# Rescheduling the attention, prep and FFN slots of the pre-LN attention/MoE kernel, with the transposed-attention copy moved from ScalarE to VectorE

A Trainium2 kernel in raw Bass, reviewed for correctness before it was run.

## The reference

~~~python
import numpy as np
import jax
import jax.numpy as jnp
def _softmax(x, axis=-1):
    return jax.nn.softmax(x, axis=axis)
def _gelu(x):
    return jax.nn.gelu(x, approximate=True)
def _silu(x):
    return jax.nn.silu(x)
def _sigmoid(x):
    return jax.nn.sigmoid(x)
def _layernorm(x, axis=-1, eps=1e-05):
    m = jnp.mean(x, axis=axis, keepdims=True)
    v = jnp.var(x, axis=axis, keepdims=True)
    return (x - m) / jnp.sqrt(v + eps)
def _scatter_add(tgt, idx, src, axis=0):
    return tgt.at[idx].add(src)
def _segment_sum(src, seg, n):
    return jax.ops.segment_sum(src, seg, n)
kernel_name = 'mk_seq_preln_d1_jaxref_r8_666251'
def setup_inputs(seed: int=0):
    np.random.seed(seed)
    _w = jnp.asarray
    def _L0_attn_setup():
        import jax, jax.numpy as jnp
        import numpy as np
        B, S, E = (4, 256, 128)
        H, KVH = (16, 4)
        D = E // H
        QL, KVL = (64, 32)
        ROPE_BASE = 10000.0
        def _rope(x):
            d = x.shape[-1]
            inv_freq = 1.0 / ROPE_BASE ** (jnp.arange(0, d, 2, dtype=jnp.float32) / d)
            t = jnp.arange(x.shape[1], dtype=jnp.float32)
            freqs = jnp.outer(t, inv_freq)
            cos = jnp.cos(freqs)[None, :, None, :].astype(x.dtype)
            sin = jnp.sin(freqs)[None, :, None, :].astype(x.dtype)
            x1, x2 = (x[..., ::2], x[..., 1::2])
            r1 = x1 * cos - x2 * sin
            r2 = x1 * sin + x2 * cos
            return jnp.stack([r1, r2], axis=-1).reshape(x.shape)
        key = jax.random.key(seed)
        ks = jax.random.split(key, 7)
        s = 0.02
        return {'x': jax.random.normal(ks[0], (B, S, E), dtype=jnp.float32), 'Wqa': jax.random.normal(ks[1], (E, QL), dtype=jnp.float32) * s, 'Wqb': jax.random.normal(ks[2], (QL, E), dtype=jnp.float32) * s, 'Wkva': jax.random.normal(ks[3], (E, KVL), dtype=jnp.float32) * s, 'Wkvb': jax.random.normal(ks[4], (KVL, KVH * D * 2), dtype=jnp.float32) * s, 'Wout': jax.random.normal(ks[5], (E, E), dtype=jnp.float32) * s, 'bout': jax.random.normal(ks[6], (E,), dtype=jnp.float32) * s}
    _L0_attn_in = _L0_attn_setup()
    def _L0_ffn_setup():
        import jax, jax.numpy as jnp
        import numpy as np
        B, S, D_MODEL, D_FF, E, R, TOP_K = (4, 256, 128, 512, 8, 16, 2)
        key = jax.random.key(seed)
        ks = jax.random.split(key, 9)
        sd = 1.0 / np.sqrt(D_MODEL)
        return {'hidden_states': jax.random.normal(ks[0], (B, S, D_MODEL), jnp.float32), 'wi': jax.random.normal(ks[1], (D_FF, D_MODEL), jnp.float32) * sd, 'bi': jax.random.normal(ks[2], (D_FF,), jnp.float32) * 0.01, 'wo': jax.random.normal(ks[3], (D_MODEL, D_FF), jnp.float32) * (1.0 / np.sqrt(D_FF)), 'bo': jax.random.normal(ks[4], (D_MODEL,), jnp.float32) * 0.01, 'lora_A': jax.random.normal(ks[5], (E, R, D_MODEL), jnp.float32) * sd, 'lora_B': jax.random.normal(ks[6], (E, D_FF, R), jnp.float32) * 0.02, 'gate_w': jax.random.normal(ks[7], (E, D_MODEL), jnp.float32) * sd, 'gate_b': jax.random.normal(ks[8], (E,), jnp.float32) * 0.01}
    _L0_ffn_in = _L0_ffn_setup()
    _d = {'L0_attn_x': _L0_attn_in['x'], 'L0_attn_Wqa': _L0_attn_in['Wqa'], 'L0_attn_Wqb': _L0_attn_in['Wqb'], 'L0_attn_Wkva': _L0_attn_in['Wkva'], 'L0_attn_Wkvb': _L0_attn_in['Wkvb'], 'L0_attn_Wout': _L0_attn_in['Wout'], 'L0_attn_bout': _L0_attn_in['bout'], 'L0_ffn_wi': _L0_ffn_in['wi'], 'L0_ffn_bi': _L0_ffn_in['bi'], 'L0_ffn_wo': _L0_ffn_in['wo'], 'L0_ffn_bo': _L0_ffn_in['bo'], 'L0_ffn_lora_A': _L0_ffn_in['lora_A'], 'L0_ffn_lora_B': _L0_ffn_in['lora_B'], 'L0_ffn_gate_w': _L0_ffn_in['gate_w'], 'L0_ffn_gate_b': _L0_ffn_in['gate_b']}
    _x0 = _d['L0_attn_x']
    _d['L0_attn_x'] = jax.random.normal(jax.random.fold_in(jax.random.key(seed), 1), (4, 512, 128), dtype=_x0.dtype)
    del _x0
    return _d
def reference(L0_attn_x, L0_attn_Wqa, L0_attn_Wqb, L0_attn_Wkva, L0_attn_Wkvb, L0_attn_Wout, L0_attn_bout, L0_ffn_wi, L0_ffn_bi, L0_ffn_wo, L0_ffn_bo, L0_ffn_lora_A, L0_ffn_lora_B, L0_ffn_gate_w, L0_ffn_gate_b):
    def _L0_attn_ref(x, Wqa, Wqb, Wkva, Wkvb, Wout, bout):
        import jax, jax.numpy as jnp
        import numpy as np
        B, S, E = (4, 256, 128)
        H, KVH = (16, 4)
        D = E // H
        QL, KVL = (64, 32)
        ROPE_BASE = 10000.0
        def _rope(x):
            d = x.shape[-1]
            inv_freq = 1.0 / ROPE_BASE ** (jnp.arange(0, d, 2, dtype=jnp.float32) / d)
            t = jnp.arange(x.shape[1], dtype=jnp.float32)
            freqs = jnp.outer(t, inv_freq)
            cos = jnp.cos(freqs)[None, :, None, :].astype(x.dtype)
            sin = jnp.sin(freqs)[None, :, None, :].astype(x.dtype)
            x1, x2 = (x[..., ::2], x[..., 1::2])
            r1 = x1 * cos - x2 * sin
            r2 = x1 * sin + x2 * cos
            return jnp.stack([r1, r2], axis=-1).reshape(x.shape)
        b, s, _ = x.shape
        scale = D ** (-0.5)
        q = (x @ Wqa @ Wqb).reshape(b, s, H, D)
        kv = (x @ Wkva @ Wkvb).reshape(b, s, KVH, D, 2)
        k, v = (kv[..., 0], kv[..., 1])
        q = _rope(q)
        k = _rope(k)
        g = H // KVH
        k = jnp.repeat(k, g, axis=2)
        v = jnp.repeat(v, g, axis=2)
        scores = jnp.einsum('bqhd,bkhd->bhqk', q, k) * scale
        causal = jnp.triu(jnp.ones((s, s), dtype=bool), k=1)
        scores = jnp.where(causal[None, None], -jnp.inf, scores)
        w = jax.nn.softmax(scores, axis=-1)
        out = jnp.einsum('bhqk,bkhd->bqhd', w, v).reshape(b, s, E)
        return out @ Wout + bout
    def _L0_ffn_ref(hidden_states, wi, bi, wo, bo, lora_A, lora_B, gate_w, gate_b):
        import jax, jax.numpy as jnp
        import numpy as np
        B, S, D_MODEL, D_FF, E, R, TOP_K = (4, 256, 128, 512, 8, 16, 2)
        logits = jnp.einsum('bsd,ed->bse', hidden_states, gate_w) + gate_b
        scores = jax.nn.softmax(logits, axis=-1)
        top_v, top_i = jax.lax.top_k(scores, TOP_K)
        val_sum = top_v.sum(axis=-1)
        out = jnp.zeros_like(hidden_states)
        for e in range(E):
            count = (top_i == e).sum(axis=-1).astype(hidden_states.dtype)
            gate = count * val_sum
            inter = jnp.einsum('bsd,fd->bsf', hidden_states, wi) + bi + jnp.einsum('bsr,fr->bsf', jnp.einsum('bsd,rd->bsr', hidden_states, lora_A[e]), lora_B[e])
            h = jax.nn.relu(inter)
            expert_out = jnp.einsum('bsf,df->bsd', h, wo) + bo
            out = out + gate[..., None] * expert_out
        return out
    x = L0_attn_x
    x = x + _L0_attn_ref(_layernorm(x, axis=-1), L0_attn_Wqa, L0_attn_Wqb, L0_attn_Wkva, L0_attn_Wkvb, L0_attn_Wout, L0_attn_bout)
    x = x + _L0_ffn_ref(_layernorm(x, axis=-1), L0_ffn_wi, L0_ffn_bi, L0_ffn_wo, L0_ffn_bo, L0_ffn_lora_A, L0_ffn_lora_B, L0_ffn_gate_w, L0_ffn_gate_b)
    return x
_drawn_inputs = setup_inputs
def setup_inputs(seed=0):
    import zlib
    import numpy as np
    out = dict(_drawn_inputs(seed))
    spreads = {}
    factors = {'L0_attn_Wqa': 8.0,
     'L0_attn_Wqb': 8.0,
     'L0_attn_Wkva': 8.0,
     'L0_attn_Wkvb': 8.0,
     'L0_attn_Wout': 8.0,
     'L0_ffn_bi': 8.0,
     'L0_ffn_bo': 6.452,
     'L0_ffn_gate_b': 29.636,
     'L0_attn_bout': 5.313}
    for name, (base, spread) in spreads.items():
        noise = np.random.default_rng([zlib.crc32(name.encode()), seed]).standard_normal(out[name].shape)
        drawn = base * np.exp(spread * noise) if base else spread * noise
        out[name] = jnp.asarray(drawn.astype(out[name].dtype))
    for name, factor in factors.items():
        out[name] = (out[name] * factor).astype(out[name].dtype)
    return out
~~~

## The kernel before

This version passed the check below.

Parts that the change does not touch are left out, as marked.

~~~python
from contextlib import ExitStack
import concourse.bass as bass
from concourse import mybir
ALU = mybir.AluOpType
ACT = mybir.ActivationFunctionType
AX = mybir.AxisListType
F32 = mybir.dt.float32
BF16 = mybir.dt.bfloat16
P = 128
LN_EPS = 1e-5
MASKED = -1e30
SLOTS = 8
MAX_ROW = 48
NPOS = 11
MAX_UNITS = 11
EXP_UNITS = 10
MAX_LEAD = 6
FIRST_AT = [(2, 2), (2, 6), (2, 8), (3, 0)]
RELU_AT = [(2, 3), (2, 7), (2, 9), (3, 0)]
SECOND_AT = [(2, 5), (2, 9), (3, 1), (3, 2)]
HIDDEN_AT = [(2, 6), (2, 10), (3, 2), (3, 3)]
DOWN_AT = [(3, 4), (3, 5), (3, 6), (3, 7)]
SETUP_IDENT = 3
SETUP = 9
def max_at(n, g, p):
    if p < MAX_UNITS - MAX_LEAD:
        return n + 1, (g + 1) % 4, p + MAX_LEAD
    return n + 2, (g + 2) % 4, p - (MAX_UNITS - MAX_LEAD)
def max_place(k):
    if k == 0:
        return 0, 0, 4, P
    if k < 3:
        return 1, 2 * (k - 1), 2, 2 * P
    if k < 7:
        return 2, k - 3, 1, 3 * P
    return 3, k - 7, 1, 4 * P
def exp_place(k):
    if k < 4:
        return [(k, 0, 0)]
    if k < 8:
        return [(k - 4, 1, 0), (k - 4, 3, 3 * P)]
    return [(2 * (k - 8), 2, 0), (2 * (k - 8) + 1, 2, 2 * P)]
def bass_preln_attention_moe_lora(nc: bass.Bass, x, w_q, w_kv, w_big, rows, tables, y):
    B, _, T, E = x.shape
    S = T * P
    D = 8
    H = E // D
    G = 4
    HG = H // G
    HK = H + G
    QL = w_q.shape[0]
    KVL = w_kv.shape[0]
    NE = 8
    R = P // NE
    FC = 4
    QKV = (HK + G) * D
    SCALE = float(D) ** -0.5
    assert S == 512 and E == P and HG == 4 and T == 4
    with ExitStack() as ctx:
        def sb(name, shape, dt=F32):
            return ctx.enter_context(nc.sbuf_tensor(name, shape, dt))
        def sem(name):
            return ctx.enter_context(nc.semaphore(name))
# ... lines 64 to 115 left out
        x_bias = sb("x_bias", [P, T, E])
        att_t = sb("att_t", [P, S])
        x1 = sb("x1", [P, T, E])
        st2 = sb("st2", [P, T, 6])
# ... lines 120 to 147 left out
        max_ps = ctx.enter_context(nc.psum_tensor("max_ps", [P, 2, S], F32))
        sc_ps = ctx.enter_context(nc.psum_tensor("sc_ps", [P, 2, S], F32))
        pv_ps = ctx.enter_context(nc.psum_tensor("pv_ps", [P, S], F32))
        a_ps = ctx.enter_context(nc.psum_tensor("a_ps", [P, S], F32))
        f_ps = ctx.enter_context(nc.psum_tensor("f_ps", [P, 2, S], F32))
# ... lines 153 to 167 left out
        a_full = sem("a_full")
        f_full = [sem("f_full0"), sem("f_full1")]
        passed = sem("passed")
        x1_done = sem("x1_done")
# ... lines 172 to 193 left out
        bias_added = sem("bias_added")
        att_t_done = sem("att_t_done")
        stats2 = sem("stats2")
        rstd2_done = sem("rstd2_done")
# ... lines 198 to 218 left out
        HEAD_START = [(stats2, 1), (hid_done, FC), (ffn_done, 1), (y_done, 1), (y_out, 16)]
        block = ctx.enter_context(nc.Block())
        def a_jobs(first, last):
            jobs = []
            for g in range(G):
                if not (last and g >= 2):
                    jobs += [("q_t", g), ("k_t", g)]
                if g > 0 and not (last and g == 3):
                    jobs.append(("max_t", g))
                if not (first and g == 0):
                    jobs.append(("out_t", g))
                if g == 0:
                    jobs.append(("max_t", g))
            return jobs
        PRO_JOBS = [("q_t", 0), ("k_t", 0), ("q_t", 1), ("k_t", 1), ("max_t", 0)]
        def a_index(b, name, g=0):
            if isinstance(b, int) and b < 0:
                return PRO_JOBS.index((name, g))
            if isinstance(b, int) and b == B:
                return (len(PRO_JOBS) + len(a_jobs(True, False)) + (B - 2) * len(a_jobs(False, False))
                        + len(a_jobs(False, True)))
            first, last = isinstance(b, int) and b == 0, isinstance(b, int) and b == B - 1
            k = a_jobs(first, last).index((name, g))
            if first:
                return len(PRO_JOBS) + k
            return (b - 1) * len(a_jobs(False, False)) + (len(PRO_JOBS) + len(a_jobs(True, False)) + k)
        def a_previous(b, name, g=0):
# ... lines 246 to 254 left out
            if k == 0:
                return a_reader("out_t", 4 * b - 2) if not isinstance(b, int) or b else a_reader("max_t", 0)
            before, at = jobs[k - 1]
            return a_reader(before, 4 * b + at + {"q_t": 2, "k_t": 2, "out_t": -1, "max_t": 1}[before])
        def a_reader(name, group):
            return {"q_t": qt_done, "k_t": kt_done, "out_t": att_done, "max_t": maxt_done}[name], group + 1
        F_PREP = [["xn1_t", "qkv1"], ["qkv0"]]
        F_FFN = [["x1", "xn2_t", "logit", "u1_t", "c0", "c0+", "c2", "c2+"],
                 ["att_t", "u", "ud_t", "c1", "c1+", "c3", "c3+", "ffn"]]
        def f_bank(name):
            return 0 if name in F_PREP[0] + F_FFN[0] else 1
        def f_use(b, name):
            bank = f_bank(name)
            if name in F_PREP[bank]:
                ffns = 0 if isinstance(b, int) and b < 2 else b - 2
                preps, k = b, F_PREP[bank].index(name)
            else:
                ffns, k = b, F_FFN[bank].index(name)
                preps = min(b + 3, B) if isinstance(b, int) else b + 3
            return bank, len(F_FFN[bank]) * ffns + (len(F_PREP[bank]) * preps + k)
        def f_previous(b, name):
# ... lines 276 to 291 left out
        def f_reader(b, name):
# ... lines 293 to 296 left out
            return {"xn1_t": (xn1t_done, b + 1), "qkv0": (raw_done, 2 * b + 1), "qkv1": (raw_done, 2 * b + 2),
                    "att_t": (att_t_done, b + 1), "x1": (x1_done, b + 1), "xn2_t": (xn2t_done, b + 1),
                    "u": (u_done, 2 * b + 2), "logit": (logit_read, b + 1), "u1_t": (ut_done, 2 * b + 1),
                    "ud_t": (ut_done, 2 * b + 2), "ffn": (ffn_done, b + 2)}[name]
# ... lines 301 to 320 left out
        def _(sp):
# ... lines 322 to 338 left out
            def store(b):
                sp.wait_ge(y_done, b + 2)
                sp.dma_start(y[b], y_sb[:, :, :]).then_inc(y_out, 16)
            def step(b, first=False, last=False, load=True):
                for g in range(G):
                    if g == 1:
# ... lines 345 to 347 left out
                    if not (last and g == 3):
                        max_rows(4 * b + g + 1, (g + 1) % G)
                    if g == 3 and not first:
                        store(b - 1)
            load_x(1)
            max_rows(0, 0)
            step(0, first=True)
            with sp.Fori(1, B - 2) as b:
                step(b)
# ... lines 357 to 361 left out
        def _(pool):
# ... lines 363 to 391 left out
            def rstd1_of(b):
                rstd(stats1, b + 1, mv1, ve1, rstd1, c_pool, 2 * b if not isinstance(b, int) or b else 1, rstd1_done)
            def rotate_products(b):
                pool.wait_ge(raw_done, 2 * b + 2)
# ... lines 396 to 416 left out
            def clear_later_keys(n, g, k):
# ... lines 418 to 421 left out
                if col is None:
                    v = pr[:, u0:u1_, :].rearrange("p u (i q) -> p (u i) q", i=2)[:, :, 0:P]
                else:
                    v = pr[:, u0:u1_, col:col + P]
                nc.gpsimd.affine_select(out=v, in_=v, compare_op=ALU.is_ge, fill=0.0, base=0,
# ... lines 427 to 434 left out
            def rstd2_of(b):
                rstd(stats2, b + 2, mv2, ve2, rstd2, c_pool2, b + 1, rstd2_done)
            def step(b, first=False, last=False):
                for g in range(G):
                    n = 4 * b + g
                    if g == 0 and not last:
                        rstd1_of(b + 1)
                    if g == 1 and not first:
                        rstd2_of(b - 1)
                    if g == 1 and not last:
                        rotate_sums(b + 1)
                    clear_later_keys(n, g, 0)
                    if g == 0 and not first:
                        values(b, 3, 4)
                        add_out_bias(b - 1)
# ... lines 450 to 462 left out
            values(0, 3, 4)
            step(0, first=True)
            with pool.Fori(1, B - 1) as b:
                step(b)
# ... lines 467 to 470 left out
        def _(act):
            def a_read(b, name, g=0):
                act.wait_ge(a_full, a_index(b, name, g) + 1)
            def raw_copy(b, j):
                bank, k = f_use(b, f"qkv{j}")
                act.wait_ge(f_full[bank], k + 1)
                if j == 0:
                    wait_from(act, rope_done, b)
                    wait_from(act, v_done, 2 * b)
                nc.scalar.activation(raw[:, 2 * j:2 * j + 2, :],
                                     f_ps[:, bank, 0:2 * QKV].rearrange("p (t c) -> p t c", t=2), ACT.Copy)\
                  .then_inc(raw_done, 1)
            def k_t_copy(n, step, slot, g):
                a_read(step, "k_t", slot)
                wait_from(act, sc_full, EXP_UNITS * (n - 3))
                nc.scalar.activation(k_t[0:64, g, 0, :], a_bf[0:64, 0:S], ACT.Copy)
                nc.scalar.activation(k_t[64:P, g, 1, :], a_bf[64:P, 0:S], ACT.Copy).then_inc(kt_done, 1)
            def max_t_copy(n, step, slot):
                a_read(step, "max_t", slot)
                wait_from(act, max_rows_in, 32 * n)
                nc.scalar.activation(max_t[:, :, :], a_bf[0:6, :].rearrange("p (a q) -> p a q", a=2), ACT.Copy)\
                  .then_inc(maxt_done, 1)
            def exp_unit(n, g, k):
                if k == 0:
                    wait_from(act, pv_full, n - 1)
                act.wait_ge(sc_full, EXP_UNITS * n + k + 1)
                nc.scalar.activation(probs[:, g % 2, k, :], sc_ps[:, k % 2, :], ACT.Exp, scale=SCALE)\
                  .then_inc(exp_done, 1)
            def o_copy(n):
                act.wait_ge(pv_full, n + 1)
                wait_from(act, att_done, n)
                nc.scalar.activation(o_sb[:, :], pv_ps[:, :], ACT.Copy).then_inc(o_copied, 1)
            def f_copy(b, name, out, ready):
                bank, k = f_use(b, name)
                act.wait_ge(f_full[bank], k + 1)
                nc.scalar.activation(out[:, :], f_ps[:, bank, :], ACT.Copy).then_inc(ready, 1)
            def router_exp(b):
                act.wait_ge(logit_done, b + 1)
                nc.scalar.activation(ex[:, :, :], logit[:, :, :], ACT.Exp).then_inc(ex_done, 1)
            def relu(b, c):
                bank, k = f_use(b, f"c{c}")
                act.wait_ge(f_full[bank], k + 1)
                act.wait_ge(hid_done, FC * (b + 1))
                nc.scalar.activation(relu1[:, c, :], f_ps[:, bank, :], ACT.Relu, bias=bi[:, c:c + 1])\
                  .then_inc(relu_done, 1)
            def ffn_task(b, g, p):
                if (g, p) == (0, 9):
                    f_copy(b, "att_t", att_t, att_t_done)
                if (g, p) == (1, 4):
                    f_copy(b, "xn2_t", xn2_t, xn2t_done)
                if (g, p) == (1, 7):
                    router_exp(b)
                if (g, p) == (2, 1):
                    f_copy(b, "u1_t", u1_t, ut_done)
                if (g, p) == (2, 4):
                    f_copy(b, "ud_t", ud_t, ut_done)
                if (g, p) in RELU_AT:
                    relu(b, RELU_AT.index((g, p)))
            def step(b, first=False, last=False):
                for g in range(G):
                    n = 4 * b + g
                    for p in range(NPOS):
                        if p == (7 if g else 9) and not (last and g == 3):
                            max_t_copy(n + 1, b, g)
                        if p < EXP_UNITS:
                            exp_unit(n, g, p)
                        if p == 3 and not (last and g >= 2):
                            k_t_copy(n + 2, b, g, (g + 2) % G)
                        if g == 0 and p == 5 and not last:
                            f_copy(b + 1, "xn1_t", xn1_t, xn1t_done)
                        if p == 4 and not (first and g == 0):
                            o_copy(n - 1)
                        if g == 0 and not last:
                            if p == 7:
                                raw_copy(b + 1, 0)
                            if p == 8:
                                raw_copy(b + 1, 1)
                        if not first:
                            ffn_task(b - 1, g, p)
            act.wait_ge(wqkv_ps, 1)
            nc.scalar.activation(wqkv[:, :], max_ps[:, 0, 0:QKV], ACT.Copy).then_inc(wqkv_done, 1)
            f_copy(0, "xn1_t", xn1_t, xn1t_done)
            raw_copy(0, 0)
            raw_copy(0, 1)
            act.wait_ge(cleared, 1)
            k_t_copy(0, -1, 0, 0)
            k_t_copy(1, -1, 1, 1)
            max_t_copy(0, -1, 0)
            act.wait_ge(big_in, 32)
            step(0, first=True)
            with act.Fori(1, B - 1) as b:
                step(b)
            step(B - 1, last=True)
            o_copy(4 * B - 1)
            for g in range(G):
                for p in range(NPOS):
                    ffn_task(B - 1, g, p)
        @block.vector
        def _(dve):
# ... lines 570 to 577 left out
            def normalise(xs, mv, rs, out, tiles, ready):
# ... lines 579 to 581 left out
                if t == T - 1:
                    last.then_inc(ready, 1)
            def stats1_of(b):
                dve.wait_ge(x_in, 16 * (b + 1))
                norm_stats(x_sb, st1, mv1, c_prep, b + 1, stats1)
            def normalise1(b, half):
                dve.wait_ge(rstd1_done, b + 1)
                wait_from(dve, xn1t_done, b)
                normalise(x_sb, mv1, rstd1, xn1, range(2 * half, 2 * half + 2), xn1_done)
            def rotate_first(j):
# ... lines 592 to 599 left out
                if j == 1:
                    last.then_inc(rope_done, 1)
            def high_q(b):
                dve.wait_ge(rope_done, b + 1)
                wait_from(dve, qt_done, 4 * b)
                nc.vector.tensor_copy(q_slots[:, :, 0:3, :], rq[:, :, :].rearrange("p r (o d) -> p r o d", o=1)
                                      .to_broadcast([P, T * H, 3, D])).then_inc(high_done, 1)
            def high_k(b):
                wait_from(dve, kt_done, 4 * b)
                for e in range(2):
# ... lines 610 to 612 left out
            def rests_first():
# ... lines 614 to 616 left out
                nc.vector.tensor_tensor(rest_k[:, :, :], rk[:, :, :], k_slots[:, :, 0, 2, :], ALU.subtract).then_inc(rest_done, 1)
            def mid_q(b):
                dve.wait_ge(rest_done, 2 * b + 1)
                nc.vector.tensor_copy(q_slots[:, :, 3:6:2, :], rest_q[:, :, :].rearrange("p r (o d) -> p r o d", o=1)
                                      .to_broadcast([P, T * H, 2, D])).then_inc(mid_done, 1)
            def mid_k(b):
                dve.wait_ge(rest_done, 2 * b + 2)
                for e in range(2):
                    last = nc.vector.tensor_copy(k_slots[:, :, e, 0:6:5, :], rest_k[:, :, :].rearrange("p r (o d) -> p r o d", o=1)
                                                 .to_broadcast([P, T * G, 2, D]))
                last.then_inc(mid_done, 1)
            def low_q(b):
                dve.wait_ge(mid_done, 2 * b + 1)
                nc.vector.tensor_tensor(q_slots[:, :, 4, :], rest_q[:, :, :], q_slots[:, :, 3, :], ALU.subtract)\
                  .then_inc(parts_done, 1)
            def low_k(b):
                dve.wait_ge(mid_done, 2 * b + 2)
                for e in range(2):
# ... lines 635 to 640 left out
                  .then_inc(qt_done, 1)
            def max_unit(n, g, k):
                t, h0, nh, width = max_place(k)
                dve.wait_ge(max_full, MAX_UNITS * n + k + 1)
                if k == 0:
                    wait_from(dve, max_parts_done, n)
                src = max_ps[:, (g + k) % 2, 0:nh * width].rearrange("p (h k) -> p h k", h=nh)
                nc.vector.tensor_reduce(neg_max[:, t, h0:h0 + nh], src, AX.X, ALU.max, negate=True)\
                  .then_inc(max_done, 1)
            def split_max(n):
                dve.wait_ge(max_done, MAX_UNITS * (n + 1))
                wait_from(dve, maxt_done, n)
                nc.vector.tensor_copy(max_parts[:, :, :, 0], neg_max[:, :, :]).then_inc(c_max, 1)
                dve.wait_ge(c_max, 3 * n + 1)
                nc.vector.tensor_tensor(max_rest[:, :, :], neg_max[:, :, :], max_parts[:, :, :, 0], ALU.subtract)\
                  .then_inc(c_max, 1)
                dve.wait_ge(c_max, 3 * n + 2)
                nc.vector.tensor_copy(max_parts[:, :, :, 1], max_rest[:, :, :]).then_inc(c_max, 1)
                dve.wait_ge(c_max, 3 * n + 3)
                nc.vector.tensor_tensor(max_parts[:, :, :, 2], max_rest[:, :, :], max_parts[:, :, :, 1], ALU.subtract)\
                  .then_inc(max_parts_done, 1)
            def normalise_att(n, b, step, slot, g):
                dve.wait_ge(a_full, a_index(step, "out_t", slot) + 1)
                v = a_ps[:, :].rearrange("p (t h d) -> p t h d", t=T, h=HG)
                nc.vector.reciprocal(rcp[:, :, :], v[:, :, :, D]).then_inc(c_att, 1)
                dve.wait_ge(c_att, n + 1)
                if g == 0:
                    wait_from(dve, att_t_done, b)
                nc.vector.tensor_tensor(att[:, :, HG * g:HG * g + HG, :], v[:, :, :, 0:D],
                                        rcp[:, :, :].rearrange("p t (h o) -> p t h o", o=1)
                                        .to_broadcast([P, T, HG, D]), ALU.mult).then_inc(att_done, 1)
            def residual(b):
                bank, k = f_use(b, "x1")
                dve.wait_ge(f_full[bank], k + 1)
                dve.wait_ge(bias_added, b + 1)
                dve.wait_ge(y_done, b + 1)
                nc.vector.tensor_tensor(x1[:, :, :], f_ps[:, bank, :].rearrange("p (t d) -> p t d", t=T),
                                        x_bias[:, :, :], ALU.add).then_inc(x1_done, 1)
            def stats2_of(b):
                dve.wait_ge(x1_done, b + 1)
                norm_stats(x1, st2, mv2, c_ffn, (ROUTER_CHAIN + 1) * b + 1, stats2)
            def normalise2(b, half):
                dve.wait_ge(rstd2_done, b + 1)
                normalise(x1, mv2, rstd2, xn2, range(2 * half, 2 * half + 2), xn2_done)
            def over(a):
                return a[:, :].rearrange("p (t o) -> p t o", o=1).to_broadcast([P, T, NE])
            ROUTER_CHAIN = 13
            def linked(b, i):
                dve.wait_ge(c_ffn, (ROUTER_CHAIN + 1) * b + (i + 1))
            def link(ins):
                ins.then_inc(c_ffn, 1)
            rank = rank_row.rearrange("p (o e) -> p o e", o=1).to_broadcast([P, T, NE])
            def router_logits(b):
                bank, k = f_use(b, "logit")
                dve.wait_ge(f_full[bank], k + 1)
                nc.vector.tensor_tensor(logit[:, :, :], f_ps[:, bank, 0:T * NE].rearrange("p (t e) -> p t e", t=T),
                                        gate_b_row.rearrange("p (o e) -> p o e", o=1).to_broadcast([P, T, NE]),
                                        ALU.add).then_inc(logit_read, 1)
                dve.wait_ge(logit_read, b + 1)
                link(nc.vector.tensor_reduce(lmax[:, :], logit[:, :, :], AX.X, ALU.max))
                linked(b, 1)
                nc.vector.tensor_tensor(logit[:, :, :], logit[:, :, :], over(lmax), ALU.subtract)\
                  .then_inc(logit_done, 1)
# ... lines 704 to 733 left out
                nc.vector.tensor_tensor(hot_d[:, :, :], hot2[:, :, :], hot1[:, :, :], ALU.subtract).then_inc(hot_done, 1)
            def low_rank(b, expert):
                bank, k = f_use(b, "u")
                dve.wait_ge(f_full[bank], k + 1)
                if expert == 0:
                    linked(b, 6)
                else:
                    dve.wait_ge(hot_done, b + 1)
                out, hot = ((u1, hot1), (ud, hot_d))[expert]
                nc.vector.tensor_tensor(out[:, :, :, :], f_ps[:, bank, :].rearrange("p (t e r) -> p t e r", t=T, e=NE),
                                        hot[:, :, :].rearrange("p t (e o) -> p t e o", o=1)
                                        .to_broadcast([P, T, NE, R]), ALU.mult).then_inc(u_done, 1)
            def hidden(b, c):
                bank, k = f_use(b, f"c{c}+")
                dve.wait_ge(f_full[bank], k + 1)
                nc.vector.scalar_tensor_tensor(out=hid[:, c, :], in0=f_ps[:, bank, :], scalar=neg_bi[:, c:c + 1],
                                               in1=relu1[:, c, :], op0=ALU.max, op1=ALU.add).then_inc(hid_done, 1)
            def add_out_const(b):
                bank, k = f_use(b, "ffn")
                dve.wait_ge(f_full[bank], k + 1)
                nc.vector.tensor_tensor(ffn[:, :, :], f_ps[:, bank, :].rearrange("p (t d) -> p t d", t=T),
                                        out_const[:, :].rearrange("p (o d) -> p o d", o=1).to_broadcast([P, T, E]),
                                        ALU.add).then_inc(ffn_done, 1)
            def output(b):
                dve.wait_ge(ffn_done, b + 2)
                dve.wait_ge(y_out, 16 * (b + 1))
                for t in range(T):
                    last = nc.vector.scalar_tensor_tensor(out=y_sb[:, t, :], in0=ffn[:, t, :], scalar=gate[:, t:t + 1],
                                                          in1=x1[:, t, :], op0=ALU.mult, op1=ALU.add)
                last.then_inc(y_done, 1)
            def ffn_task(b, g, p):
                if (g, p) == (0, 10):
                    residual(b)
                if (g, p) == (1, 0):
                    stats2_of(b)
                if (g, p) == (1, 2):
                    normalise2(b, 0)
                if (g, p) == (1, 3):
                    normalise2(b, 1)
                if (g, p) in ROUTER_AT:
                    task, *args = ROUTER_AT[g, p]
                    task(b, *args)
                if (g, p) in HIDDEN_AT:
                    hidden(b, HIDDEN_AT.index((g, p)))
                if (g, p) == (3, 8):
                    add_out_const(b)
                if (g, p) == (3, 9):
                    output(b)
            def step(b, first=False, last=False):
                for g in range(G):
                    n = 4 * b + g
                    for p in range(NPOS):
                        if p == 5 and not (last and g == 3):
                            split_max(n + 1)
                        m, place, k = max_at(n, g, p)
                        if not (last and (g == 3 or g == 2 and k < MAX_LEAD)):
                            max_unit(m, place, k)
                        if p == 1 and not (last and g >= 2):
                            q_t_copy(n + 2, b, g, (g + 2) % G)
                        if p == (8 if g else 6) and not (first and g == 0):
                            normalise_att(n - 1, b if g else b - 1, b, g, (g - 1) % G)
                        if not last and (g, p) in PREP_AT:
                            task, *args = PREP_AT[g, p]
                            task(b + 1, *args)
                        if not first:
                            ffn_task(b - 1, g, p)
            ROUTER_AT = {(1, 6): [router_logits], (1, 7): [router_best], (1, 8): [router_ties, 3], (1, 9): [router_first],
                         (1, 10): [low_rank, 0], (2, 0): [router_others], (2, 1): [router_next],
                         (2, 2): [router_ties, 10], (2, 3): [router_second], (2, 4): [low_rank, 1]}
            PREP_AT = {(0, 0): [stats1_of], (0, 2): [normalise1, 0], (0, 3): [normalise1, 1], (1, 4): [high_q],
                       (1, 6): [high_k], (1, 7): [mid_q], (1, 9): [low_q], (1, 10): [mid_k], (2, 0): [low_k]}
            stats1_of(0)
            nc.vector.memset(q_parts[:, :, MAX_ROW:], 0.0)
            nc.vector.memset(k_parts[:, :, :, MAX_ROW:MAX_ROW + 3], 1.0)
            nc.vector.memset(k_parts[:, :, :, MAX_ROW + 3:], 0.0)
            normalise1(0, 0)
            normalise1(0, 1)
            nc.vector.memset(k_t[64:P, :, 0, :].bitcast(F32), 0.0)
            nc.vector.memset(k_t[0:64, :, 1, :].bitcast(F32), 0.0).then_inc(cleared, 1)
            rotate_first(0)
            rotate_first(1)
            high_q(0)
            high_k(0)
            rests_first()
            for task in (mid_q, mid_k, low_q, low_k):
                task(0)
            q_t_copy(0, -1, 0, 0)
            dve.wait_ge(big_in, 32)
            nc.vector.tensor_scalar(neg_bi[:, :], bi, -1.0, None, ALU.mult)
            dve.wait_ge(const_ps, 1)
            nc.vector.scalar_tensor_tensor(out=out_const[:, :], in0=bo_row, scalar=2.0, in1=max_ps[:, 1, 0:E],
                                           op0=ALU.mult, op1=ALU.add).then_inc(const_done, 1)
            for k in range(MAX_UNITS):
                max_unit(0, 0, k)
                if k == 1:
                    q_t_copy(1, -1, 1, 1)
            split_max(0)
            for k in range(MAX_LEAD):
                max_unit(1, 1, k)
            step(0, first=True)
            with dve.Fori(1, B - 1) as b:
                step(b)
# ... lines 836 to 841 left out
        def _(pe):
# ... lines 843 to 848 left out
            def project(b, j):
                bank = f_write(b, f"qkv{j}")
                pe.wait_ge(xn1t_done, b + 1)
                for i in range(2):
                    t = 2 * j + i
                    last = nc.tensor.matmul(f_ps[:, bank, i * QKV:(i + 1) * QKV], xn1_t[:, t * P:(t + 1) * P], wqkv[:, :],
                                            start=True, stop=True)
                last.then_inc(f_full[bank], 1)
            def xn1_transpose(b):
                f_transpose(b, "xn1_t", lambda t: xn1[:, t, :], xn1_done, b + 1)
            def q_transpose(b, step, slot, g):
                a_write(step, "q_t", slot)
                pe.wait_ge(parts_done, 2 * b + 1)
# ... lines 862 to 904 left out
            def weigh_values(n, b, g, k):
                j = (0, 1, 3, 2)[k]
                if k == 0:
                    wait_from(pe, o_copied, n)
                    pe.wait_ge(v_done, 2 * b + (2 if g == G - 1 else 1))
                pe.wait_ge(masked, 4 * n + k + 1)
                for h in range(HG):
# ... lines 912 to 923 left out
            def f_transpose(b, name, src, ready, value):
                bank = f_write(b, name)
                pe.wait_ge(ready, value)
                for t in range(T):
                    last = nc.tensor.transpose(f_ps[:, bank, t * P:(t + 1) * P], src(t), ident_f[:, :])
                last.then_inc(f_full[bank], 1)
            def token_major(b, name, lhs, rhs, width, ready, value):
                bank = f_write(b, name)
                pe.wait_ge(ready, value)
                for t in range(T):
                    last = nc.tensor.matmul(f_ps[:, bank, t * width:(t + 1) * width], lhs[:, t * P:(t + 1) * P], rhs,
                                            start=True, stop=True)
                last.then_inc(f_full[bank], 1)
            def first_expert(b, c):
                bank = f_write(b, f"c{c}")
                nc.tensor.matmul(f_ps[:, bank, :], wi_t[:, c, :], xn2_t[:, :], start=True, stop=False, skip_group_check=True)
                pe.wait_ge(ut_done, 2 * b + 1)
                nc.tensor.matmul(f_ps[:, bank, :], lb_t[:, c, :], u1_t[:, :], start=False, stop=False,
                                 skip_group_check=True).then_inc(f_full[bank], 1)
            def second_expert(b, c):
                bank = f_write(b, f"c{c}+")
                pe.wait_ge(ut_done, 2 * b + 2)
                nc.tensor.matmul(f_ps[:, bank, :], lb_t[:, c, :], ud_t[:, :], start=False, stop=True,
                                 skip_group_check=True).then_inc(f_full[bank], 1)
            def down(b, t):
                if t == 0:
                    f_write(b, "ffn")
                    pe.wait_ge(hid_done, FC * (b + 2))
                bank, _ = f_use(b, "ffn")
                for c in range(FC):
                    last = nc.tensor.matmul(f_ps[:, bank, t * P:(t + 1) * P], hid[:, c, t * P:(t + 1) * P],
                                            wo_t[:, c, :], start=c == 0, stop=c == FC - 1)
                if t == T - 1:
                    last.then_inc(f_full[bank], 1)
            def ffn_task(b, g, p):
                if (g, p) == (0, 8):
                    f_transpose(b, "att_t", lambda t: att[:, t, :, :].rearrange("p h d -> p (h d)"), att_done, 4 * (b + 1))
                if (g, p) == (0, 10):
                    token_major(b, "x1", att_t, wout, P, att_t_done, b + 1)
                if (g, p) == (1, 4):
                    f_transpose(b, "xn2_t", lambda t: xn2[:, t, :], xn2_done, b + 1)
                if (g, p) == (1, 5):
                    token_major(b, "logit", xn2_t, gate_t, NE, xn2t_done, b + 1)
                    token_major(b, "u", xn2_t, la_t, P, xn2t_done, b + 1)
                if (g, p) == (2, 0):
                    f_transpose(b, "u1_t", lambda t: u1[:, t, :, :].rearrange("p e r -> p (e r)"), u_done, 2 * b + 1)
                if (g, p) == (2, 4):
                    f_transpose(b, "ud_t", lambda t: ud[:, t, :, :].rearrange("p e r -> p (e r)"), u_done, 2 * b + 2)
                if (g, p) in FIRST_AT:
                    first_expert(b, FIRST_AT.index((g, p)))
                if (g, p) in SECOND_AT:
                    second_expert(b, SECOND_AT.index((g, p)))
                if (g, p) in DOWN_AT:
                    down(b, DOWN_AT.index((g, p)))
            def step(b, first=False, last=False):
                for g in range(G):
                    n = 4 * b + g
                    for p in range(NPOS):
                        if p == (8 if g else 6) and not (first and g == 0):
                            out_transpose(n - 1, b, g)
                        m, place, k = max_at(n, g, p)
                        if not (last and (g == 3 or g == 2 and k < MAX_LEAD)):
                            max_unit(m, place, k)
                        if p < EXP_UNITS:
                            exp_unit(n, g, p)
                        if p < T and not (first and g == 0):
                            weigh_values(n - 1, b if g else b - 1, (g - 1) % G, p)
                        if not (last and g >= 2):
                            if p == 1:
                                q_transpose(b + (g >= 2), b, g, (g + 2) % G)
                            if p == 2:
                                k_transpose(b + (g >= 2), b, g, (g + 2) % G)
                        if p == (6 if g else 8) and not (last and g == 3):
                            max_transpose(n + 1, b, g)
                        if g == 0 and not last:
                            if p == 4:
                                xn1_transpose(b + 1)
                            if p == 6:
                                project(b + 1, 0)
                            if p == 7:
                                project(b + 1, 1)
                        if not first:
                            ffn_task(b - 1, g, p)
            pe.wait_ge(small_in, 32)
            nc.tensor.matmul(max_ps[:, 0, 0:P], wq_in[:, 0:P], wq_in[:, P:2 * P], start=True, stop=True)
            nc.tensor.matmul(max_ps[:, 0, P:QKV], wkv_in[:, 0:P], wkv_in[:, P:P + QKV - P], start=True, stop=True)\
              .then_inc(wqkv_ps, 1)
            pe.wait_ge(setup, SETUP_IDENT)
            xn1_transpose(0)
            pe.wait_ge(wqkv_done, 1)
            project(0, 0)
            project(0, 1)
            pe.wait_ge(big_in, 32)
            for c in range(FC):
                last = nc.tensor.matmul(max_ps[:, 1, 0:E], bi[:, c:c + 1].to_broadcast([P, P]), wo_t[:, c, :],
                                        start=c == 0, stop=c == FC - 1)
            last.then_inc(const_ps, 1)
            pe.wait_ge(setup, SETUP)
            pe.wait_ge(cleared, 1)
            q_transpose(0, -1, 0, 0)
            k_transpose(0, -1, 0, 0)
            for k in range(MAX_UNITS):
                if k == 1:
                    pe.wait_ge(const_done, 1)
                max_unit(0, 0, k)
                if k == 1:
                    q_transpose(0, -1, 1, 1)
                if k == 4:
                    k_transpose(0, -1, 1, 1)
            max_transpose(0, -1, 0)
            for k in range(MAX_LEAD):
                max_unit(1, 1, k)
            step(0, first=True)
            with pe.Fori(1, B - 1) as b:
                step(b)
# ... lines 1039 to 1045 left out
def kernel(**inputs):
# ... lines 1047 to 1051 left out
    B, S, E = x.shape
    T = S // P
    G, D = 4, 8
    H = E // D
    NE, R, _ = w["L0_ffn_lora_A"].shape
    F = w["L0_ffn_wi"].shape[0]
    FC = F // P
# ... lines 1059 to 1068 left out
    rank = np.tile(np.arange(NE, 0, -1, dtype=np.float32), (P, 1))
# ... lines 1070 to 1087 left out
    args = [nc.dram_tensor(k, v.shape, mybir.dt.from_np(v.dtype), kind="ExternalInput").ap() for k, v in arrays.items()]
    y = nc.dram_tensor("y", (B, P, T, E), F32, kind="ExternalOutput").ap()
# ... lines 1090 to 1093 left out
~~~

## The change

The change retimes the hand-placed slots of the software pipeline so that each engine finds its operand ready when it reaches a slot. Query and key transposes and their copies start one position earlier, the out-transpose and max-transpose positions shift, and the next batch's split into high, mid and low parts finishes inside group 1. The copy of the transposed attention output leaves ScalarE for VectorE, which lets the output projection run one slot earlier. The expert slots are spread out to match the later `ud_t` transpose.

~~~diff
--- before.py
+++ after.py
@@ -14,13 +14,13 @@
 NPOS = 11
 MAX_UNITS = 11
 EXP_UNITS = 10
 MAX_LEAD = 6
-FIRST_AT = [(2, 2), (2, 6), (2, 8), (3, 0)]
-RELU_AT = [(2, 3), (2, 7), (2, 9), (3, 0)]
-SECOND_AT = [(2, 5), (2, 9), (3, 1), (3, 2)]
-HIDDEN_AT = [(2, 6), (2, 10), (3, 2), (3, 3)]
-DOWN_AT = [(3, 4), (3, 5), (3, 6), (3, 7)]
+FIRST_AT = [(2, 2), (2, 7), (2, 9), (3, 0)]
+RELU_AT = [(2, 3), (2, 8), (2, 10), (3, 0)]
+SECOND_AT = [(2, 6), (2, 10), (3, 1), (3, 3)]
+HIDDEN_AT = [(2, 7), (3, 0), (3, 2), (3, 4)]
+DOWN_AT = [(3, 5), (3, 6), (3, 7), (3, 8)]
 SETUP_IDENT = 3
 SETUP = 9
 def max_at(n, g, p):
     if p < MAX_UNITS - MAX_LEAD:
@@ -513,29 +513,27 @@
                 act.wait_ge(hid_done, FC * (b + 1))
                 nc.scalar.activation(relu1[:, c, :], f_ps[:, bank, :], ACT.Relu, bias=bi[:, c:c + 1])\
                   .then_inc(relu_done, 1)
             def ffn_task(b, g, p):
-                if (g, p) == (0, 9):
-                    f_copy(b, "att_t", att_t, att_t_done)
                 if (g, p) == (1, 4):
                     f_copy(b, "xn2_t", xn2_t, xn2t_done)
                 if (g, p) == (1, 7):
                     router_exp(b)
                 if (g, p) == (2, 1):
                     f_copy(b, "u1_t", u1_t, ut_done)
-                if (g, p) == (2, 4):
+                if (g, p) == (2, 5):
                     f_copy(b, "ud_t", ud_t, ut_done)
                 if (g, p) in RELU_AT:
                     relu(b, RELU_AT.index((g, p)))
             def step(b, first=False, last=False):
                 for g in range(G):
                     n = 4 * b + g
                     for p in range(NPOS):
-                        if p == (7 if g else 9) and not (last and g == 3):
+                        if p == (7 if g or first else 8) and not (last and g == 3):
                             max_t_copy(n + 1, b, g)
                         if p < EXP_UNITS:
                             exp_unit(n, g, p)
-                        if p == 3 and not (last and g >= 2):
+                        if p == 2 and not (last and g >= 2):
                             k_t_copy(n + 2, b, g, (g + 2) % G)
                         if g == 0 and p == 5 and not last:
                             f_copy(b + 1, "xn1_t", xn1_t, xn1t_done)
                         if p == 4 and not (first and g == 0):
@@ -668,8 +666,12 @@
                     wait_from(dve, att_t_done, b)
                 nc.vector.tensor_tensor(att[:, :, HG * g:HG * g + HG, :], v[:, :, :, 0:D],
                                         rcp[:, :, :].rearrange("p t (h o) -> p t h o", o=1)
                                         .to_broadcast([P, T, HG, D]), ALU.mult).then_inc(att_done, 1)
+            def att_t_copy(b):
+                bank, k = f_use(b, "att_t")
+                dve.wait_ge(f_full[bank], k + 1)
+                nc.vector.tensor_copy(att_t[:, :], f_ps[:, bank, :]).then_inc(att_t_done, 1)
             def residual(b):
                 bank, k = f_use(b, "x1")
                 dve.wait_ge(f_full[bank], k + 1)
                 dve.wait_ge(bias_added, b + 1)
@@ -761,8 +763,10 @@
                     last = nc.vector.scalar_tensor_tensor(out=y_sb[:, t, :], in0=ffn[:, t, :], scalar=gate[:, t:t + 1],
                                                           in1=x1[:, t, :], op0=ALU.mult, op1=ALU.add)
                 last.then_inc(y_done, 1)
             def ffn_task(b, g, p):
+                if (g, p) == (0, 8):
+                    att_t_copy(b)
                 if (g, p) == (0, 10):
                     residual(b)
                 if (g, p) == (1, 0):
                     stats2_of(b)
@@ -784,14 +788,16 @@
                     n = 4 * b + g
                     for p in range(NPOS):
                         if p == 5 and not (last and g == 3):
                             split_max(n + 1)
+                        if (g, p) == (0, 0) and not last:
+                            stats1_of(b + 1)
                         m, place, k = max_at(n, g, p)
                         if not (last and (g == 3 or g == 2 and k < MAX_LEAD)):
                             max_unit(m, place, k)
-                        if p == 1 and not (last and g >= 2):
+                        if p == 0 and not (last and g >= 2):
                             q_t_copy(n + 2, b, g, (g + 2) % G)
-                        if p == (8 if g else 6) and not (first and g == 0):
+                        if p == (9 if g else 5) and not (first and g == 0):
                             normalise_att(n - 1, b if g else b - 1, b, g, (g - 1) % G)
                         if not last and (g, p) in PREP_AT:
                             task, *args = PREP_AT[g, p]
                             task(b + 1, *args)
@@ -799,10 +805,10 @@
                             ffn_task(b - 1, g, p)
             ROUTER_AT = {(1, 6): [router_logits], (1, 7): [router_best], (1, 8): [router_ties, 3], (1, 9): [router_first],
                          (1, 10): [low_rank, 0], (2, 0): [router_others], (2, 1): [router_next],
                          (2, 2): [router_ties, 10], (2, 3): [router_second], (2, 4): [low_rank, 1]}
-            PREP_AT = {(0, 0): [stats1_of], (0, 2): [normalise1, 0], (0, 3): [normalise1, 1], (1, 4): [high_q],
-                       (1, 6): [high_k], (1, 7): [mid_q], (1, 9): [low_q], (1, 10): [mid_k], (2, 0): [low_k]}
+            PREP_AT = {(0, 2): [normalise1, 0], (0, 3): [normalise1, 1], (1, 3): [high_q],
+                       (1, 4): [high_k], (1, 7): [mid_q], (1, 8): [mid_k], (1, 9): [low_q], (1, 10): [low_k]}
             stats1_of(0)
             nc.vector.memset(q_parts[:, :, MAX_ROW:], 0.0)
             nc.vector.memset(k_parts[:, :, :, MAX_ROW:MAX_ROW + 3], 1.0)
             nc.vector.memset(k_parts[:, :, :, MAX_ROW + 3:], 0.0)
@@ -957,18 +963,18 @@
                     last.then_inc(f_full[bank], 1)
             def ffn_task(b, g, p):
                 if (g, p) == (0, 8):
                     f_transpose(b, "att_t", lambda t: att[:, t, :, :].rearrange("p h d -> p (h d)"), att_done, 4 * (b + 1))
-                if (g, p) == (0, 10):
+                if (g, p) == (0, 9):
                     token_major(b, "x1", att_t, wout, P, att_t_done, b + 1)
                 if (g, p) == (1, 4):
                     f_transpose(b, "xn2_t", lambda t: xn2[:, t, :], xn2_done, b + 1)
                 if (g, p) == (1, 5):
                     token_major(b, "logit", xn2_t, gate_t, NE, xn2t_done, b + 1)
                     token_major(b, "u", xn2_t, la_t, P, xn2t_done, b + 1)
                 if (g, p) == (2, 0):
                     f_transpose(b, "u1_t", lambda t: u1[:, t, :, :].rearrange("p e r -> p (e r)"), u_done, 2 * b + 1)
-                if (g, p) == (2, 4):
+                if (g, p) == (2, 5):
                     f_transpose(b, "ud_t", lambda t: ud[:, t, :, :].rearrange("p e r -> p (e r)"), u_done, 2 * b + 2)
                 if (g, p) in FIRST_AT:
                     first_expert(b, FIRST_AT.index((g, p)))
                 if (g, p) in SECOND_AT:
@@ -978,9 +984,9 @@
             def step(b, first=False, last=False):
                 for g in range(G):
                     n = 4 * b + g
                     for p in range(NPOS):
-                        if p == (8 if g else 6) and not (first and g == 0):
+                        if p == (9 if g else 5) and not (first and g == 0):
                             out_transpose(n - 1, b, g)
                         m, place, k = max_at(n, g, p)
                         if not (last and (g == 3 or g == 2 and k < MAX_LEAD)):
                             max_unit(m, place, k)
@@ -988,13 +994,13 @@
                             exp_unit(n, g, p)
                         if p < T and not (first and g == 0):
                             weigh_values(n - 1, b if g else b - 1, (g - 1) % G, p)
                         if not (last and g >= 2):
+                            if p == 0:
+                                q_transpose(b + (g >= 2), b, g, (g + 2) % G)
                             if p == 1:
-                                q_transpose(b + (g >= 2), b, g, (g + 2) % G)
-                            if p == 2:
                                 k_transpose(b + (g >= 2), b, g, (g + 2) % G)
-                        if p == (6 if g else 8) and not (last and g == 3):
+                        if p == (6 if g or first else 7) and not (last and g == 3):
                             max_transpose(n + 1, b, g)
                         if g == 0 and not last:
                             if p == 4:
                                 xn1_transpose(b + 1)
~~~

## The check

The check is the build for the chip, then a run in the instruction-level simulator with its race detector on. The run must end, and the outputs must be finite and agree with the reference within bounds. The ways it can end:

A. it passes
B. a data race: two accesses to the same memory (SBUF, PSUM or DRAM) that nothing orders, a PSUM bank conflict among them
C. a semaphore race: a wait that different increments can meet, or an increment or clear that is not ordered with a wait and can change what the wait sees
D. deadlock or hang: instructions wait on each other for ever, whether the build finds the cycle, the simulator stops, or the run times out
E. NaN or inf turns up in an output or on the way
F. wrong values: finite, but they differ from the reference by more than the check allows
G. a read of memory that was never written or still holds another tile's data, or an access out of bounds
H. the build refuses the kernel: no space, an operand or instruction that the hardware rules do not allow, or a check of the builder such as low-precision accumulation
I. the chip stops the program with an error

## The review, before the run

Slots are written (g, p). Every engine runs its slots in order, so the questions are bank order, semaphore counts and wait cycles.

**`a_ps` job order.** `a_jobs` fixes q, k, out, max for g=0 and q, k, max, out for g>0.
- PE now issues 0, 1, 5, 7 for g=0 and 0, 1, 6, 9 for g>0. In the first step g=0 has no out, and max is at 6. All match.
- Readers follow: `q_t_copy` at DVE 0, `k_t_copy` at ACT 2, `max_t_copy` at ACT 8 (7 for g>0 or first), `normalise_att` at DVE 5 or 9.
- The q write at (2,0) needs `att_done` 4b+1, which DVE (1,9) supplies. Max at (0,7) needs `att_done` 4b, from DVE (0,5). Out at (g,9) needs `maxt_done` n+2, from ACT (g,7).

**`f_ps` bank order.**
- Bank 0: xn1_t (0,4), qkv1 (0,7), x1 (0,9), xn2_t (1,4), logit (1,5), u1_t (2,0), c0 (2,2), c0+ (2,6), c2 (2,9), c2+ (3,1).
- Bank 1: qkv0 (0,6), att_t (0,8), u (1,5), ud_t (2,5), c1 (2,7), c1+ (2,10), c3 (3,0), c3+ (3,3), ffn (3,5).
- Both equal `F_PREP` followed by `F_FFN`, so `f_use` still gives the right count. No other matmul enters a bank between a `start=True` c and its accumulating c+.

**`att_t` on DVE.**
- `att_t_copy` waits for `f_full[bank]` at k+1 and is the only incrementer of `att_t_done`; the ACT copy is removed.
- The next bank-1 writer, `u`, waits for `att_t_done`. PE x1 at (0,9) waits for it too.
- Overwriting `att_t` is safe: the new transpose's `f_full` follows the older x1 matmuls in PE order.
- No cycle: PE (0,8) needs `raw_done` from ACT (0,7) and `att_done` from DVE (0,5), both earlier.
- Source and destination are fp32, so values do not change.

**Expert chain.**
- The tightest point is (3,0). PE c3 waits for `hid_done` of c1 from DVE (3,0). DVE reaches it after `q_t_copy`, which needs the PE (3,0) q transpose. PE issues that transpose before `ffn_task`, so there is no cycle.
- ACT relu c3 at (3,0) then follows PE.
- c2 at (2,9) waits for hidden c0 at DVE (2,7), which follows PE (2,6). `down` starts at (3,5) after hidden c3 at (3,4). `add_out_const` at DVE (3,8) follows the last `down` at PE (3,8).

**Early q/k.**
- `q_t_copy` at DVE (g,0) needs PE (g,0), including `weigh_values(n-1, ..., 0)`. That needs Pool's first mask of n-1, made from exp units of the previous group.
- `stats1_of` now precedes this wait and needs only `x_in`.
- `high_q` at (1,3) needs `qt_done` 4(b+1), set at DVE (1,0). `high_k` at (1,4) needs `kt_done` from ACT (1,2).
- PE (2,0) and (2,1) need `parts_done` from `low_q` (1,9) and `low_k` (1,10).
- mid_q, mid_k, low_q, low_k is the prologue's order, so the `mid_done` thresholds hold.

**Least trusted: `mid_k` at (1,8),** formerly (1,10). It waits for `rest_done` from Pool code that is not shown.
- While DVE stands there, its max unit of (1,8) is already done, so PE can pass the max units of (1,9) and (1,10) and issue exp unit 9. ACT then finishes all ten units of group 1.
- So Pool can finish all group-1 masks even if the rests come after them.
- A rest placed after group 2's first mask, which takes four exp units, would already have stuck the old version at (1,10). DVE there let PE get only to (2,1).

**Maxima and DMA.** `max_rows` for n+1 still follows `maxt_done`, which follows all eleven max reductions. `max_t` reuse still waits for `max_rows_in`.

**Last step and epilogue.** q and k are skipped for g≥2. The epilogue replays `ffn_task` with the same relative order, including the DVE copy at (0,8). No new memory, shape or instruction kind appears.

A 87%, B 4%, C 2%, D 5%, E 0.3%, F 1%, G 0.3%, H 0.3%, I 0.1%.

Forecast: A

## The result

The version passed the check.

## Which parts matter

Each of these was run through the same check:

- the change without its part at lines 18 to 518 (from `FIRST_AT = [(2, 2), (2, 6), (2, 8), (3, 0)]`) of the kernel before: failed with a data race ("PsumBankConflict: PSUM bank conflict (core 0): Activation READ(f_ps) and the earlier DVE READ(f_ps) both use PSUM bank 7, partitions 0-31, and nothing orders them: the earlier instruction is DVE instruction #183 and engine Activation is only synchronized with DVE instructions through #181. Two engines may not access one 2048-byte PSUM bank within the same 32-partition quadrant at the same time, reads included and whether or not their bytes overlap (here partitions 0-127 on DVE and 0-127 on Activation): the bank is one single-ported RAM per partition and ")
- the change without its part at lines 525 to 533 (from `if (g, p) == (2, 4):`) of the kernel before: passed the check
- the change without its part at lines 537 to 765 (from `if p == 3 and not (last and g >= 2):`) of the kernel before: deadlocked ("DeadlockException: Deadlock detected! / simulate(): machine quiescent with 23 timeline(s) still parked — deadlock: /   core 0 I-1486: parked on SemWait { wait: SyncWait { sync_type: semaphore, id: 118, ant_name: Some("max_full"), wait_mode: sem_ge_reg, wait_value: None, wait_reg: Some("DVE_tmp_1483") }, receive_overhead_ns: 7 }")

## Why

Two of the partial runs bear on the copy move.

**One copier per `att_t`.** In the passing version ScalarE's `f_copy(b, "att_t", att_t, att_t_done)` is gone. VectorE's `att_t_copy` is the one that increments `att_t_done`.
- It waits with `dve.wait_ge(f_full[bank], k + 1)`. For FFN 0, `f_use` gives bank 1 and index 8·0 + 3 = 3, so the wait is for 4. PE's earlier bank-1 uses are `qkv0` for batches 0, 1 and 2, the last at (0,6) of step 1. The `att_t` transpose at (0,8) is then the fourth.
- The reader table is keyed by event, `"att_t": (att_t_done, b + 1)`, so a new engine needs no new counts. It hands the bank on to `u`.

**The removal decides safety.** The run without lines 18 to 518 restored ScalarE's copy at (0,9) beside the new VectorE copy. It also restored the old slot tables.
- Two engines then read bank 1 of `f_ps` after the same `f_full` value, with nothing between them.
- The simulator reported "Activation READ(f_ps) and the earlier DVE READ(f_ps) both use PSUM bank 7". The PSUM tensors take 2+2+1+1+2 banks, so bank 7 fits the second bank of `f_ps`, where `att_t` lives.
- The Trainium skill's page "PSUM — Partial Sum Buffer" says read against read on one bank and quadrant also collides.
- That version also held two increments of `att_t_done` per batch. The run stopped on the bank conflict.

**The addition is just as needed.** The run without lines 537 to 765 had neither copy, and kept `k_t_copy` at position 3.
- In step 1, PE issues its max and exp units of (0,9). In `ffn_task` at (0,9) it then waits in `token_major(b, "x1", att_t, wout, P, att_t_done, b + 1)`. No printed line of that version increments `att_t_done`.
- PE's next max unit stands later, at (0,10). VectorE runs past (0,9) to its own max unit at (0,10) and waits on `max_full` for it. The printed waiter is on `max_full` with a VectorE register, which agrees. The report names one of 23 parked timelines, so the exact wait is a reading.

**Slot margin of the copy.** VectorE copies at (0,8), and PE needs the result at (0,9). At (0,10) the copy would stand behind VectorE's max unit of (0,10). PE issues that unit only after its wait at (0,9), so the two would block each other (not run).

**The expert chain at (3,0).** PE issues c3 at (3,0). The bank's previous use is c1+, whose reader is `hidden` c1, now also at (3,0).
- PE issues its max unit and q transpose of (3,0) before `ffn_task`, so VectorE reaches `hidden`.
- With `hidden` c1 at (3,1), VectorE would first want PE's max unit of (3,1), which stands after c3 (not run).

**`a_ps` order.** In a middle step PE issues q, k, out, max at 0, 1, 5, 7 when g is 0, and q, k, max, out at 0, 1, 6, 9 otherwise. This matches `a_jobs`. Max before out in the g=0 slot would put PE out of step with the indices that the readers wait for (not run).

**Parts that are only timing.** Without lines 525 to 533, `ud_t` is copied at ScalarE (2,4), and `max_t_copy` stays at 9 for g=0. That version passed. The `ud_t` copy at ScalarE (2,4) then waits for the transpose that PE issues at (2,5), and PE's order of jobs does not depend on the move.

**Not settled.** The slot tables, `k_t_copy` at 2, the earlier q/k splits and PE's moves were not undone on their own. `f_previous`, `rests_first` and Pool's order are partly left out, so their part rests on the pass itself.

## On a chip

The pass leaves open whether the new slots are faster. It also leaves open whether the dense completion increments from several engines meet the event-accel deadlock that the Trainium skill's page "VectorE: DVE Perf Modes" warns of on trn2. Nothing shown says whether the simulator models that.

## The review in hindsight

The forecast was right. The deciding step was that `att_t_copy` "is the only incrementer of `att_t_done`; the ACT copy is removed", joined to the handover of bank 1 from `qkv0` to `att_t` to `u`. The first and third partial runs agree with it: with two copiers the bank conflicts, and with none the pipeline hangs.

The slot-by-slot listing of both `f_ps` banks and of the `a_ps` jobs closed the order questions. The (3,0) argument was also sound, since it placed PE's q transpose before c3.

The place named as least trusted, `mid_k` at (1,8), was undone in none of the partial runs. One argument given for it, that a late rest would already have stuck the old version, rests partly on code that is left out; the pass agrees with it. The review called (3,0) the tightest point but did not say that `hidden` c1 could stand no later, nor that `att_t_copy` must come before VectorE's max unit of (0,10).

## What to carry to other kernels

When a copy out of PSUM moves to another engine, check that the old copy is gone and the new one is called. Both left in, with nothing to order them, can be a bank conflict even between two reads, and neither left in can be a hang that shows on another semaphore. Then check that the semaphore the bank's next writer waits for is incremented once per use, by the new reader. A slot move that keeps the order of uses in each PSUM bank may be only timing, as in the run that left one such part out, but its waits across engines still have to be checked for a cycle.
